# A change to a kernel

A Trainium2 kernel in Tile. Each change is traced through the code before it is run; then its result is given, and at the end why.

## The inputs

From the reference program:

~~~python
kernel_name = 'mk_flamingo_gated_d1_seqx_r8_c1d5ba'
~~~

The reference program's inputs, by name, type and shape:

~~~text
x: float32 [16, 128, 128]
ctx_768: float32 [16, 77, 96]
g_xattn: float32 [1]
g_ffn: float32 [1]
L0_xattn_Wq: float32 [128, 128]
L0_xattn_bq: float32 [128]
L0_xattn_Wkv: float32 [256, 96]
L0_xattn_bkv: float32 [256]
L0_xattn_Wo: float32 [128, 128]
L0_xattn_bo: float32 [128]
L0_ffn_Wg: float32 [4, 128, 4]
L0_ffn_bg: float32 [4, 4]
L0_ffn_W1: float32 [4, 128, 512]
L0_ffn_b1: float32 [4, 512]
L0_ffn_W2: float32 [4, 512, 128]
L0_ffn_b2: float32 [4, 128]
~~~

## The kernel

This version passes the check below. Parts that the changes do not touch are left out, as marked.

~~~python
import math
from contextlib import ExitStack
import concourse.bass as bass
import concourse.tile as tile
from concourse import mybir
from concourse._compat import with_exitstack
from concourse.bass import ds, ts
from concourse.masks import make_identity
F32 = mybir.dt.float32
I32 = mybir.dt.int32
AF = mybir.ActivationFunctionType
ALU = mybir.AluOpType
AX = mybir.AxisListType
PSUM = bass.MemoryType.PSUM
P = 128
NH = 16
DH = 8
EPS = 1e-5
PATH = [(3, 0), (3, 1), (0, 1), (0, 2), (1, 2), (3, 2)]
PAIR_AT = [1, 2, 6, 7, 11, 12]
BORDERS = {(0, 0): (1, 1), (0, 1): (0, 0), (1, 0): (3, 3), (1, 1): (2, 0), (2, 1): (4, 2)}
@with_exitstack
# ... lines 23 to 42 left out
):
    nc = tc.nc
    B, L, D = x.shape
    M, C = ctx_768.shape[1:]
    R, _, E = Wg.shape
    F = W1.shape[2]
    NF = F // P
    BB = 4
    NB = B // BB
    TB = BB * L
# ... lines 53 to 61 left out
        def __getattr__(self, name):
            f = getattr(nc.gpsimd, name)
            return lambda *a, **kw: tc.keep_in_program_order(f(*a, **kw))
    gp = Pinned()
    const = ctx.enter_context(tc.tile_pool(name="const", bufs=1))
    keep = ctx.enter_context(tc.tile_pool(name="keep", bufs=1))
    work = ctx.enter_context(tc.tile_pool(name="work", bufs=2))
    small = ctx.enter_context(tc.tile_pool(name="small", bufs=3))
    p_m = ctx.enter_context(tc.tile_pool(name="p_m", bufs=2, space=PSUM))
    scope = ExitStack()
    p_tr = scope.enter_context(tc.tile_pool(name="p_tr", bufs=2, space=PSUM))
    p_sc = scope.enter_context(tc.tile_pool(name="p_sc", bufs=2, space=PSUM))
    def banks2(name):
        return p_sc.tile([P, 2, 512], F32, tag="sc", name=name)
    def bank_tr(name):
        return p_tr.tile([P, 512], F32, tag="tr", name=name)
    def bank(name):
        return p_m.tile([P, 512], F32, tag="m", name=name)
    x_sb = keep.tile([P, B, D], F32, name="x_sb")
    ctx_sb = keep.tile([M, B, C], F32, name="ctx_sb")
    wkv_n = const.tile([P, 2, C], F32, name="wkv_n")
    wq_n = const.tile([D, D], F32, name="wq_n")
    cols_n = const.tile([E * NF, P], F32, name="cols_n")
    bqc = const.tile([P, 1], F32, name="bqc")
    wkT = const.tile([C + 1, D], F32, name="wkT")
    wvT = const.tile([C + 1, D], F32, name="wvT")
    nc.scalar.dma_start(wkv_n, Wkv.rearrange("(t p) c -> p t c", p=P))
    wg_sb = const.tile([D, R, E], F32, name="wg_sb")
# ... lines 90 to 94 left out
    ident = const.tile([P, P], F32, name="ident")
# ... lines 96 to 108 left out
    NROW = R * E + 2
    row_n = const.tile([1, NROW], F32, name="row_n")
# ... lines 111 to 115 left out
    bo_row = const.tile([1, D], F32, name="bo_row")
    nc.sync.dma_start(bo_row, bo.rearrange("(o d) -> o d", o=1))
    wo_n = const.tile([D, D], F32, name="wo_n")
    nc.sync.dma_start(wo_n, Wo)
    blk = const.tile([P, 2 * D], F32, name="blk")
    zero = const.tile([P, P], F32, name="zero")
    nc.vector.memset(zero, 0.0)
    ones = const.tile([1, P], F32, name="ones")
    nc.vector.memset(ones, 1.0)
    half = const.tile([P, BB], F32, name="half")
    nc.vector.memset(half, -0.5)
    HG = 4
    NG = NH // HG
    GW = HG * DH
    hmask = const.tile([P, HG], F32, name="hmask")
    NHALF = 2
    NT = B // NHALF
    NP = len(PATH)
    CW, ID, RW = 2 * D, 2 * D + E, 2 * D + 8
    rows = [keep.tile([P, NT, RW], F32, name=f"rows{i}") for i in range(NHALF)]
    hot = [keep.tile([P, P], F32, name=f"hot{i}") for i in range(NHALF)]
    GR = 32
    NR = P // GR
    cws = [keep.tile([P, P], F32, name=f"cws{i}") for i in range(NHALF)]
    def row(b, lo, n):
        return rows[b // NT][:, b % NT, lo : lo + n]
    akeep = ctx.enter_context(tc.tile_pool(name="akeep", bufs=1))
    MP = P // 2
    MR = M - MP
    HR = NH // 2
    HP = HG // 2
    vm = [akeep.tile([P, BB, HP * (D + 2 * DH)], F32, name=f"vm{i}") for i in range(2)]
    vr = [akeep.tile([HR * MR, BB, D], F32, name=f"vr{i}") for i in range(2)]
    nc.vector.memset(vm[0], 0.0)
    CT = 2 * MP + HR * MR
    ctxT = [akeep.tile([C + 1, BB, CT], F32, name=f"ctxT{i}") for i in range(2)]
    ctx0 = akeep.tile([C + 1, BB, M], F32, name="ctx0")
    gp.memset(ctx0[C : C + 1, :, :], 1.0)
    one = akeep.tile([P, HP, GW], F32, name="one")
# ... lines 155 to 158 left out
    one_r = akeep.tile([HR * MR, D], F32, name="one_r")
    def fill_left():
        gp.memset(one_r, 1.0)
        for base, sign in ((0, 1), (MR - 1, -1)):
            gp.affine_select(
                out=one_r, in_=one_r, compare_op=ALU.is_ge, fill=0.0, base=base,
                pattern=[[0, 2], [-sign * MR, HR], [0, DH]], channel_multiplier=sign,
            )
    wg_rows = const.tile([P, R, E, D], F32, name="wg_rows")
    W_2, W_B, WW = F, F + NF * D, F + NF * D + NF
    wall = const.tile([P, E, WW], F32, name="wall")
    dram = ctx.enter_context(tc.tile_pool(name="dram", bufs=1, space=bass.MemoryType.DRAM))
    wg_turned = dram.tile([R * E, D], F32, name="wg_turned")
    def load_experts():
        nc.sync.dma_start(wall[:, :, 0:W_2], W1.rearrange("e d f -> d e f"))
        for e in range(E):
            nc.sync.dma_start(
                wall[:, e, W_2:W_B].rearrange("p (c d) -> p c d", d=D),
                W2[e].rearrange("(c p) d -> p c d", p=P),
            )
        for g in range(NR):
            for t in range(2):
                at = g * GR + t * E
                nc.sync.dma_start(blk[at : at + E, ts(t, D)], b2)
    class Norm:
        def __init__(self, n, tag):
            self.mv = small.tile([P, n, 2], F32, tag=f"mv{tag}", name=f"mv{tag}")
            self.rstd = small.tile([P, n], F32, tag=f"rstd{tag}", name=f"rstd{tag}")
            self.n = n
        def stats(self, i, row):
            st = small.tile([P, 6], F32, tag="st", name="st")
            nc.vector.bn_stats(st, row)
            nc.vector.bn_aggr(self.mv[:, i, :], st)
        def scale(self):
            nc.vector.tensor_scalar(self.rstd, self.mv[:, :, 1], EPS, None, ALU.add)
            gp.tensor_tensor(self.rstd, self.rstd, half[:, 0 : self.n], ALU.pow)
        def apply(self, i, dst, row, eng):
            eng.tensor_scalar(
                dst, row, self.mv[:, i, 0:1], self.rstd[:, i : i + 1], ALU.subtract, ALU.mult
            )
    awork = ctx.enter_context(tc.tile_pool(name="awork", bufs=2))
    class SumNorm(Norm):
        def stats(self, i, row):
            mean, sq = self.mv[:, i, 0:1], self.mv[:, i, 1:2]
            junk = awork.tile([P, D], F32, tag="summed", name="summed")
            nc.scalar.activation(junk, row, AF.Identity, scale=1.0 / D, accum_out=mean)
            junk = awork.tile([P, D], F32, tag="summed", name="summed")
            nc.scalar.activation(junk, row, AF.Square, bias=mean, scale=-1.0, accum_out=sq)
        def scale(self):
            gp.tensor_scalar(self.rstd, self.mv[:, :, 1], 1.0 / D, EPS, ALU.mult, ALU.add)
            gp.tensor_tensor(self.rstd, self.rstd, half[:, 0 : self.n], ALU.pow)
    def mm(*args, **kw):
        nc.tensor.matmul(*args, **kw)
    def tp(*args):
        nc.tensor.transpose(*args)
    rows_b = const.tile([P, NROW], F32, name="rows_b")
    bo_b = const.tile([P, D], F32, name="bo_b")
    woT = const.tile([D, D], F32, name="woT")
    tg = const.tile([P, 2], F32, name="tg")
    NX = 6
    NPT = NP * NT
    NK = NPT + NP + 2 * NX
    num_p = const.tile([P, NT], I32, name="num_p")
    num = const.tile([P, NT], F32, name="num")
    edge = const.tile([P, 2, NT], F32, name="edge")
    tie = const.tile([P, E, E], F32, name="tie")
    steps_e = const.tile([P, 2, NP], F32, name="steps_e")
    below = const.tile([P, P], F32, name="below")
    ones_pp = const.tile([P, P], F32, name="ones_pp")
    before = const.tile([P, NK], F32, name="before")
    def routing_constants():
# ... lines 230 to 236 left out
        num_i = const.tile([P, NT], I32, name="num_i")
        g.iota(num_i, pattern=[[1, NT]], base=0, channel_multiplier=0)
        g.tensor_copy(num, num_i)
        edge_i = const.tile([P, 2, NT], I32, name="edge_i")
# ... lines 241 to 260 left out
        keys = const.tile([P, P], F32, name="keys")
        k3 = keys.rearrange("p (c t) -> p c t", t=NT)
        for at in range(E * E):
# ... lines 264 to 270 left out
        cols_k = const.tile([P, NK], F32, name="cols_k")
# ... lines 272 to 285 left out
        key_p = const.tile([P, 1], F32, name="key_p")
        nc.vector.tensor_reduce(key_p, keys, AX.X, ALU.add)
        nc.vector.tensor_scalar(before, cols_k, key_p, None, ALU.is_gt)
    curp = ctx.enter_context(tc.tile_pool(name="curp", bufs=2))
    sorted_rows = [dram.tile([NT * P, RW], F32, name=f"sorted{i}") for i in range(NHALF)]
    GATE_1, GATE_2 = 5, 10
    lgs, plans, loads = {}, {}, {}
    def after(ins, other, why):
        tc.add_manual_dep(
            ins.ins, other.ins.name,
            mybir.DependencyInfo(mybir.DependencyClass.Sync, mybir.DependencyReason.DATA),
            reason=why,
        )
    def advance(steps, n=None):
        while n is None or n > 0:
            try:
                next(steps)
            except StopIteration:
                return
            if n is not None:
                n -= 1
    def turn_rows(h, g, dst):
        ps = bank("ps_c")
        for j in range(BB):
            tp(ps[:, ts(j, P)], rows[h][:, g * BB + j, 0:D], ident)
        nc.scalar.copy(dst, ps)
    def turn_logits(h, g):
        gT = curp.tile([D, TB], F32, tag="gT", name="gT")
        turn_rows(h, g, gT)
        return gT
    def logits(r, gT):
        ps = bank("ps_lg")
        for j in range(BB):
            mm(ps[:, ts(j, E)], gT[:, ts(j, P)], wg_sb[:, r, :], start=True, stop=True)
        return ps
    def add_bg(h, r, g, ps):
        if g == 0:
            lgs[h] = small.tile([P, NT, E], F32, tag="lg", name="lg")
        nc.vector.tensor_tensor(
            lgs[h][:, ts(g, BB), :],
            ps[:, : BB * E].rearrange("p (t e) -> p t e", e=E),
            rows_b[:, ts(r, E)].unsqueeze(1).to_broadcast([P, BB, E]),
            ALU.add,
        )
    prods = {}
    def multiply(h, r, t, behind=None):
        prods[h, t] = work.tile([P, E, D], F32, tag="lp", name="lp", bufs=4)
        ins = gp.tensor_tensor(
            prods[h, t], rows[h][:, t, 0:D].unsqueeze(1).to_broadcast([P, E, D]), wg_rows[:, r],
            ALU.mult,
        )
        if behind is not None:
            after(ins, behind, "one tile for each piece of work")
    def sum_up(h, t):
        if h not in lgs:
            lgs[h] = small.tile([P, NT, E], F32, tag="lg", name="lg")
        nc.vector.tensor_reduce(lgs[h][:, t, :], prods.pop((h, t)), AX.X, ALU.add)
    def add_bg_all(h, r):
        nc.vector.tensor_tensor(
            lgs[h], lgs[h], rows_b[:, ts(r, E)].unsqueeze(1).to_broadcast([P, NT, E]), ALU.add
        )
    def gate(h, eng=nc.vector):
        lg = lgs.pop(h)
        n = NT
        d = small.tile([P, n, E, E], F32, tag="d", name="d")
# ... lines 351 to 360 left out
        top = small.tile([P, n, E], F32, tag="rank", name="rank")
# ... lines 362 to 373 left out
        mx = small.tile([P, n, 1], F32, tag="gmx", name="gmx")
# ... lines 375 to 378 left out
        dm = small.tile([P, n, E], F32, tag="dm", name="dm")
        nc.vector.tensor_tensor(dm, top, lg, ALU.mult)
        yield
        d2 = small.tile([P, n, 1], F32, tag="d2", name="d2")
# ... lines 383 to 392 left out
    def count(h):
        ps = bank("ps_n")
        mm(ps[:, :P], hot[h], ones_pp, start=True, stop=True)
        cnt = small.tile([P, P], F32, tag="cnt", name="cnt")
        nc.scalar.copy(cnt, ps[:, :P])
        return cnt
    def pairs_of(tile):
        return tile[:, NT:].rearrange("p (i n) -> p i n", i=3)[:, :, 0 : 2 * NT]
    def route(h, cnt):
        ps = bank("ps_pos")
        mm(ps[:, :NK], cnt, before, start=True, stop=False)
        mm(
            ps[:, :NPT].rearrange("p (i n) -> p i n", i=3), below, pairs_of(hot[h]),
            start=False, stop=True,
        )
        return ps
    def places(h, ps):
        pm = small.tile([P, NP, NT], F32, tag="pm", name="pm")
# ... lines 411 to 416 left out
        pos = small.tile([P, NT], F32, tag="pos", name="pos")
        nc.vector.tensor_reduce(pos, pm.rearrange("p c t -> p t c"), AX.X, ALU.add)
        pos_i = small.tile([P, NT], I32, tag="pos_i", name="pos_i")
        nc.vector.tensor_scalar(pos_i, pos, 4.0, None, ALU.mult)
        start = small.tile([P, NP + 2 * NX], F32, tag="start", name="start")
        nc.vector.tensor_copy(start, ps[:, NPT:NK])
        return pos_i, start
    def scatter(h, pos_i, t, done, behind):
        ins = nc.gpsimd.indirect_dma_start(
            out=sorted_rows[h],
            out_offset=bass.IndirectOffsetOnAxis(ap=pos_i[:, t : t + 1], axis=0),
            in_=rows[h][:, t, :],
            in_offset=None,
        )
        for other in done:
            tc.declare_no_dep(ins.ins, other.ins.name, reason="rows of their own")
        for ld in loads.get(h, []):
            after(ins, ld, "the rows before were loaded")
        if behind is not None:
            after(ins, behind, "one store for each piece of work")
        done.append(ins)
    def load(h, done):
        loads[h] = []
        for g in range(NT // BB):
            ins = nc.sync.dma_start(
                rows[h][:, ts(g, BB), :],
                sorted_rows[h].rearrange("(t p) w -> p t w", p=P)[:, ts(g, BB), :],
            )
            for st in done:
                after(ins, st, "all rows were stored")
            loads[h].append(ins)
    def plan(h, start):
        v = nc.vector
        n_e = 2 * NT
        nums = small.tile([P, n_e + NX], F32, tag="nums", name="nums")
        z = small.tile([P, NT, NP], F32, tag="z", name="z")
# ... lines 453 to 457 left out
        z2 = small.tile([P, NT, 2, NP], F32, tag="z2", name="z2")
# ... lines 459 to 467 left out
        y = small.tile([P, NX, NT - 1], F32, tag="y", name="y")
# ... lines 469 to 475 left out
        nums_i = small.tile([1, n_e + NX], I32, tag="nums_i", name="nums_i")
        v.tensor_copy(nums_i, nums[0:1, :])
        yield
        act = small.tile([P, 2, NX], F32, tag="act", name="act")
# ... lines 480 to 485 left out
        sel = small.tile([P, n_e, E], F32, tag="sel", name="sel")
# ... lines 487 to 491 left out
        selx = small.tile([P, NX, NT], F32, tag="selx", name="selx")
# ... lines 493 to 502 left out
    def take(h):
        return curp.tile([D, NT * P], F32, tag="curT", name="curT")
    def turn_half(h, g, c):
        turn_rows(h, g, c[:, ts(g, TB)])
    def turn_weights2(h):
        ps = bank("ps_cw")
        tp(ps[:, :P], cws[h], ident)
        cwT = curp.tile([P, P], F32, tag="cwT", name="cwT")
        nc.scalar.copy(cwT, ps[:, :P])
        return cwT
    def biases(cwT):
        pss = []
        for g, ps in enumerate((
            p_h.tile([P, 512], F32, tag="h", name="ps_bh"),
            p_y.tile([P, 512], F32, tag="y", name="ps_by"),
            bank("ps_b2"),
            bank("ps_b2"),
        )):
            at = slice(g * GR, (g + 1) * GR)
            mm(ps[:, : 2 * D], cwT[at, :], blk[at, :], start=True, stop=True)
            pss.append(ps)
        return pss
    def add_biases(h, g, pss):
        at = rows[h][:, ts(g, 2), 0:D]
        nc.vector.tensor_tensor(
            at, at, pss[g][:, : 2 * D].rearrange("p (t d) -> p t d", d=D), ALU.add
        )
    def keep_weights(h):
        nc.vector.tensor_copy(
            cws[h].rearrange("p (g c) -> p g c", c=GR)[:, :, 0 : 2 * E]
            .rearrange("p g (t e) -> p g t e", e=E),
            rows[h][:, :, CW:ID].rearrange("p (g t) e -> p g t e", t=2),
        )
    def piece_weights(h, sel, selx):
        cw = rows[h][:, :, CW:ID]
        w = small.tile([P, NT, 2, E], F32, tag="pw", name="pw")
# ... lines 539 to 542 left out
        pw = small.tile([P, 2 * NT], F32, tag="pws", name="pws")
        nc.vector.tensor_reduce(pw, w.rearrange("p t k e -> p (t k) e"), AX.X, ALU.add)
        wx = small.tile([P, 3, 2, NT], F32, tag="pwx", name="pwx")
# ... lines 546 to 550 left out
        pwx = small.tile([P, NX], F32, tag="pwxs", name="pwxs")
        nc.vector.tensor_reduce(pwx, wx.rearrange("p i j t -> p (i j) t"), AX.X, ALU.add)
        return pw, pwx
    def warm(n):
        ps = banks2("ps_warm")
        for _ in range(n):
            mm(ps[:, 0, :P], zero, zero, start=True, stop=True)
    junk = const.tile([1, 1], F32, name="junk")
    nc.scalar.copy(junk, zero[0:1, 0:1])
    wqT = const.tile([D, D], F32, name="wqT")
    def warm_tr(n):
        ps = bank_tr("ps_warm")
        for _ in range(n):
            mm(ps[:, :P], zero, zero, start=True, stop=True)
    def turn_wkv():
        ps = bank("ps_wkv")
        for t in range(2):
            tp(ps[:C, ts(t, P)], wkv_n[:, t, :], ident)
        for t, w in ((0, wkT), (1, wvT)):
            nc.vector.tensor_copy(
                w[0:C, :].rearrange("c (h d) -> c h d", d=DH),
                ps[:C, : 2 * D].rearrange("c (h t d) -> c t h d", t=2, d=DH)[:, t],
            )
    def turn_wq():
        ps = bank_tr("ps_wq")
        tp(ps[:, :P], wq_n, ident)
        nc.scalar.copy(wqT, ps[:, :P])
    kT = akeep.tile([D, B, M], F32, name="kT")
    qT = [akeep.tile([D, TB], F32, name=f"qT{i}") for i in range(NB)]
    norms = {}
    def norm_of(table, kind, b, n):
        norm = kind(n, f"{n}{kind.__name__[0]}")
        for j in range(n):
            table[b + j] = norm, j
    def stats_x(b):
        norm, j = norms[b]
        norm.stats(j, x_sb[:, b, :])
    def norm_x(b, eng):
        norm, j = norms[b]
        norm.apply(j, row(b, 0, D), x_sb[:, b, :], eng)
    def turn_ctx(i):
        ps = bank("ps_ct")
        for j in range(BB):
            tp(ps[:C, ts(j, M)], ctx_sb[:, i * BB + j, :], ident[:M, :M])
        if i == 0:
            nc.scalar.copy(ctx0[0:C, :, :].rearrange("c b m -> c (b m)"), ps[:C, : BB * M])
        else:
            spread_ctx(
                ctxT[i % 2][0:C, :, :], ps[:C, : BB * M].rearrange("c (b m) -> c b m", m=M)
            )
    def spread_ctx(dst, src):
        for lo, n, m0, m1 in ((0, 2, 0, MP), (2 * MP, HR, MP, M)):
            nc.scalar.copy(
                dst[:, :, lo : lo + n * (m1 - m0)].rearrange("c b (n m) -> c b n m", n=n),
                src[:, :, m0:m1].unsqueeze(2).to_broadcast([src.shape[0], BB, n, m1 - m0]),
            )
    def keys(i):
        ps = bank("ps_k")
        mm(
            ps[:, : BB * M].rearrange("d (b m) -> d b m", m=M), wkT,
            ctxT[i % 2][:, :, MP : MP + M] if i else ctx0, start=True, stop=True,
        )
        nc.scalar.copy(kT[:, ts(i, BB), :].rearrange("d b m -> d (b m)"), ps[:, : BB * M])
    xnTs = {}
    def turn_x(i, lo=0, hi=BB):
        ps = bank("ps_xt")
        for j in range(lo, hi):
            tp(ps[:, ts(j, P)], row(i * BB + j, 0, D), ident)
        at = slice(lo * P, hi * P)
        xnTs[i] = awork.tile([P, TB], F32, tag="xnT", name="xnT")
        nc.scalar.copy(xnTs[i][:, at], ps[:, at])
    def queries(i, lo=0, hi=BB):
        ps = bank("ps_q")
        at = slice(lo * P, hi * P)
        mm(ps[:, at], wqT, xnTs.pop(i)[:, at], start=True, stop=True)
        nc.scalar.activation(qT[i][:, at], ps[:, at], AF.Identity, bias=bqc)
    pss_v = {}
    def values(i, done=True):
        ps = pss_v[i] = bank("ps_v")
        for j in range(BB):
            mm(ps[:, ts(j, D)], ctxT[i % 2][:, j, 0 : 2 * MP], wvT, start=True, stop=True)
        if done:
            for j in range(BB):
                values_done(i, j, nc.scalar.copy)
    def values_done(i, j, copy):
        for k in range(2):
            copy(
                vm[i % 2][ts(k, MP), j, :]
                .rearrange("m (j n) -> m j n", j=HP)[:, :, k * DH : k * DH + D]
                .rearrange("m j (g n) -> m j g n", g=NG)[:, :, :, 0:DH],
                pss_v[i][ts(k, MP), ts(j, D)]
                .rearrange("m (g j k d) -> m k j g d", g=NG, j=HP, k=2)[:, k],
            )
    def values_left(i):
        ps = bank("ps_vr")
        for j in range(BB):
            mm(
                ps[: HR * MR, ts(j, D)], ctxT[i % 2][:, j, 2 * MP : CT], wvT,
                start=True, stop=True,
            )
        v = ps[: HR * MR, :].rearrange("m (b d) -> m b d", d=D)
        if i == 0:
            return v
        left = awork.tile([HR * MR, BB, D], F32, tag="left", name="left", bufs=1)
        nc.scalar.copy(left, v)
        values_left_done(i, left, gp)
    def values_left_done(i, v, eng):
        eng.tensor_tensor(
            vr[i % 2], v, one_r.unsqueeze(1).to_broadcast([HR * MR, BB, D]), ALU.mult
        )
    def spread_keys(b, eng=gp):
        km = awork.tile([D, HG, M], F32, tag="km", name="km")
        eng.tensor_tensor(
            km,
            kT[:, b, :].unsqueeze(1).to_broadcast([D, HG, M]),
            hmask.unsqueeze(2).to_broadcast([D, HG, M]),
            ALU.mult,
        )
        return km
    beats = []
    def scores(b, km):
        q = qT[b // BB][:, ts(b % BB, L)]
        scs = []
        for u in range(2):
            sc = banks2("sc")
            for g in range(2):
                at = slice((2 * u + g) * GW, (2 * u + g + 1) * GW)
                mm(
                    sc[:, g, : HG * M],
                    q[at, :],
                    km[at, :, :].rearrange("d h m -> d (h m)"),
                    start=True,
                    stop=True,
                )
            scs.append(sc)
        return scs
    def weights(scs, then=None):
        ex = awork.tile([P, NH * M], F32, tag="ex", name="ex")
        left = ex[:, NH * MP :].rearrange("l (h m) -> l h m", m=MR)
        d = awork.tile([P, NH, M], F32, tag="d", name="d", bufs=1)
        for u, sc in enumerate(scs):
            sv = sc[:, :, : HG * M].rearrange("l g (h m) -> l g h m", m=M)
            mx = small.tile([P, 2, HG], F32, tag="mx", name="mx")
            beats.append(nc.vector.tensor_reduce(mx, sv, AX.X, ALU.max))
            if u and then:
                then()
            nc.vector.tensor_tensor(
                d[:, ts(u, HR), :].rearrange("l (g h) m -> l g h m", h=HG),
                sv,
                mx.unsqueeze(3).to_broadcast([P, 2, HG, M]),
                ALU.subtract,
            )
            nc.scalar.activation(
                ex[:, ts(u, HR * MP)].rearrange("l (h m) -> l h m", m=MP),
                d[:, ts(u, HR), 0:MP], AF.Exp, scale=1.0 / math.sqrt(DH),
            )
        nc.scalar.activation(left, d[:, :, MP:M], AF.Exp, scale=1.0 / math.sqrt(DH))
        return ex
    def turn_weights(ex, exT, u):
        ps = bank_tr("ps_tr")
        if u < 2:
            for j in range(HR // 2):
                tp(ps[:, ts(j, L)], ex[:, ts(u * HR // 2 + j, 2 * MP)], ident)
            nc.scalar.copy(exT[:, ts(u, TB)], ps)
        else:
            for j in range(2):
                at = NH * MP + j * HR * MR
                tp(ps[: HR * MR, ts(j, L)], ex[:, at : at + HR * MR], ident)
            nc.scalar.copy(exT[: HR * MR, 2 * TB :], ps[: HR * MR, : 2 * L])
    def attend(b, exT):
        ps = bank("ps_av")
        i, j = b // BB % 2, b % BB
        for w in range(2):
            for k in range(HP + 1):
                for g in range(NG):
                    at = slice(g * GW, (g + 1) * GW)
                    if k < HP:
                        v = vm[i][:, j, k * D + g * GW : k * D + (g + 1) * GW]
                        weights, lo = one[:, k, :] if w == 0 else v, (g * HP + k) * L
                        moving = exT[:, lo : lo + L]
                    else:
                        weights = one_r[:, at] if w == 0 else vr[i][:, j, at]
                        lo = 2 * TB + g // 2 * L
                        moving = exT[: HR * MR, lo : lo + L]
                    mm(ps[at, ts(w, L)], weights, moving, start=(k == 0), stop=(k == HP))
        return ps
    def over_sums(ps):
        rs = awork.tile([D, L], F32, tag="rs", name="rs")
        nc.vector.reciprocal(rs, ps[:, 0:L])
        oT = awork.tile([D, L], F32, tag="oT", name="oT")
        beats.append(nc.vector.tensor_tensor(oT, ps[:, ts(1, L)], rs, ALU.mult))
        return oT
    def put_out(b, oT, bank):
        ps = bank("ps_o")
        mm(ps[:, :D], oT, woT, start=True, stop=True)
        nc.vector.scalar_tensor_tensor(
            row(b, D, D), ps[:, :D], tg[:, 0:1], x_sb[:, b, :],
            ALU.mult, ALU.add,
        )
    norms0 = Norm(1, "b"), Norm(1, "c"), Norm(BB - 2, "d")
    norms0[0].stats(0, x_sb[:, 0, :])
    norms0[0].scale()
    nc.vector.tensor_reduce(
        hmask, ident.rearrange("p (g k d) -> p k g d", k=HG, d=DH), AX.XY, ALU.add
    )
    fill_left()
    warm(6)
    norms0[0].apply(0, row(0, 0, D), x_sb[:, 0, :], nc.vector)
    turn_wkv()
    turn_ctx(0)
    warm_tr(1)
    turn_wq()
    turn_x(0, 0, 1)
    warm_tr(2)
    norms0[1].stats(0, x_sb[:, 1, :])
    norms0[1].scale()
    keys(0)
    warm_tr(1)
    queries(0, 0, 1)
    warm_tr(3)
    for j in range(2, BB):
        norms0[2].stats(j - 2, x_sb[:, j, :])
    norms0[2].scale()
    kms = {0: spread_keys(0, nc.vector), 1: spread_keys(1)}
    norms0[1].apply(0, row(1, 0, D), x_sb[:, 1, :], nc.vector)
    scs = scores(0, kms.pop(0))
    spread_ctx(ctxT[0], ctx0)
    turn_x(0, 1, 2)
    warm_tr(2)
    queries(0, 1, 2)
    values(0, False)
    left0 = values_left(0)
    warm_tr(3)
    ex = {0: weights(scs, lambda: values_done(0, 0, nc.scalar.copy))}
    values_left_done(0, left0, nc.vector)
    for j in range(1, BB):
        values_done(0, j, nc.vector.tensor_copy)
    for j in range(2, BB):
        norms0[2].apply(j - 2, row(j, 0, D), x_sb[:, j, :], gp)
    gp.memset(ctxT[1][C : C + 1, :, :], 1.0)
    gp.memset(blk, 0.0)
    load_experts()
    wgT = const.tile([R * E, D], F32, name="wgT")
    spread = {}
    def spread_rows():
        ps = spread[0] = bank_tr("ps_rows")
        mm(ps[:, :NROW], ones, row_n, start=True, stop=True)
        mm(ps[:, ts(1, D)], ones, bo_row, start=True, stop=True)
        tp(ps[:, 32 : 32 + E * NF], cols_n, ident[: E * NF, : E * NF])
        tp(ps[:, ts(2, D)], wo_n, ident)
        tp(ps[: R * E, ts(3, D)], wg_sb.rearrange("d r e -> d (r e)"), ident)
    def rows_done():
        ps = spread.pop(0)
        nc.vector.tensor_copy(rows_b, ps[:, :NROW])
        nc.scalar.activation(tg, rows_b[:, R * E : NROW], AF.Tanh)
# ... lines 806 to 811 left out
        )
        gp.tensor_scalar(bo_b, bo_b, tg[:, 0:1], None, ALU.mult)
        nc.sync.dma_start(wg_turned, wgT)
        nc.sync.dma_start(
            wg_rows.rearrange("p r e d -> p (r e) d"), wg_turned.unsqueeze(0).to_broadcast([P, R * E, D])
        )
    def residual(i):
        gp.tensor_tensor(
            x_sb[:, ts(i, BB), :], x_sb[:, ts(i, BB), :],
            bo_b.unsqueeze(1).to_broadcast([P, BB, D]), ALU.add,
        )
    norms1 = {}
    def stats_x1(b):
        norm, j = norms1[b]
        norm.stats(j, row(b, D, D))
        if j == norm.n - 1:
            norm.scale()
    def norm_x1(b, eng):
        norm, j = norms1[b]
        norm.apply(j, row(b, 0, D), row(b, D, D), eng)
    for b, kind, n in (
        (0, SumNorm, 4), (4, Norm, 3), (7, Norm, 1), (8, SumNorm, 4), (12, SumNorm, 2), (14, Norm, 2)
    ):
        norm_of(norms1, kind, b, n)
    for b, kind, n in ((4, Norm, 2), (6, SumNorm, 2), (8, Norm, 4), (12, SumNorm, 4)):
        norm_of(norms, kind, b, n)
    by_sums = [b for b in range(B) if type(norms1[b][0]) is SumNorm]
    extra = {b: [] for b in range(B)}
    early = {b: [] for b in range(B)}
    amid = {b: [] for b in range(B)}
    behind = {b: [] for b in range(B)}
    amid_exp = {b: [] for b in range(B)}
    constants = routing_constants()
    def spread_more():
        kms[3] = spread_keys(3)
    extra[0] += [
        lambda: turn_x(0, 2, BB), lambda: turn_ctx(1), spread_rows, lambda: queries(0, 2, BB)
    ]
    extra[1] += [lambda: keys(1)]
    amid[0] += [rows_done]
    behind[0] += [spread_more, lambda: residual(0)]
    amid[0] += [
        lambda: stats_x(6), lambda: stats_x(4), lambda: stats_x(5), lambda: norms[4][0].scale()
    ]
    behind[0] += [lambda: norm_x(4, gp), lambda: norm_x(5, gp)]
    extra[1] += [lambda: stats_x(7)]
    behind[1] += [lambda: norms[6][0].scale(), lambda: norm_x(6, gp), lambda: norm_x(7, gp), lambda: gp.memset(vm[1], 0.0)]
    extra[2] += [lambda: values_left(1), lambda: turn_x(1)]
    amid[2] += [lambda: queries(1)]
    extra[3] += [lambda: values(1)]
    behind[1] += [lambda: advance(constants, 1)]
    early[2] += [lambda: advance(constants, 2)]
    for b in (2, 5, 6):
        behind[b] += [lambda: advance(constants, 1)]
    for b, j in ((1, 8), (2, 9), (2, 10), (3, 11)):
        behind[b] += [lambda j=j: stats_x(j)]
    for b, j in ((6, 12), (7, 13), (8, 14), (8, 15)):
        amid_exp[b] += [lambda j=j: stats_x(j)]
    for i in range(2, NB):
        b = (i - 1) * BB
        at = b + i - 2
        behind[at - 1] += [
            lambda b=b: norms[b + BB][0].scale(), lambda b=b: norm_x(b + BB, gp),
            lambda b=b: norm_x(b + BB + 1, gp),
        ]
        early[at] += [lambda b=b: norm_x(b + BB + 2, gp), lambda b=b: norm_x(b + BB + 3, gp)]
        extra[b] += [lambda i=i: turn_ctx(i)]
        extra[b + 1] += [lambda i=i: keys(i), lambda i=i: values_left(i)]
        early[b + 2] += [lambda i=i: turn_x(i)]
        extra[b + 2] += [lambda i=i: queries(i)]
        extra[b + 3] += [lambda i=i: values(i)]
    for i in range(1, NB):
        extra[i * BB - 1] += [lambda i=i: residual(i)]
    for b in by_sums:
        if b < 13:
            amid_exp[b + 2] += [lambda b=b: stats_x1(b)]
    for b, js in ((5, (0, 1)), (6, (2, 3)), (7, (4, 5, 6))):
        behind[b] += [lambda j=j: norm_x1(j, gp) for j in js]
    behind[8] += [lambda: norm_x1(7, nc.vector)]
    early[B - 1] += [lambda j=j: norm_x1(j, gp) for j in range(8, 12)]
    first, stores = {}, []
    def turned0(g):
        first["gT"] = turn_logits(0, g)
    def logits0(g):
        first["lg"] = logits(0, first["gT"])
    def logits0_done(g):
        add_bg(0, 0, g, first["lg"])
    def gate0():
        first["gate"] = gate(0, gp)
        advance(first["gate"], GATE_1)
    def counted0():
        first["cnt"] = count(0)
    def routed0():
        first["ps"] = route(0, first["cnt"])
    def placed0():
        first["pos"], start = places(0, first["ps"])
        first["plan"] = plan(0, start)
    def stored0(t):
        scatter(0, first["pos"], t, stores, beats[-1])
    early[7] += [lambda: turned0(0)]
    behind[7] += [lambda: logits0(0), lambda: logits0_done(0)]
    extra[9] += [lambda: turned0(1)]
    amid[9] += [lambda: logits0(1), lambda: logits0_done(1)]
    behind[9] += [gate0]
    behind[10] += [counted0, lambda: advance(first["gate"], GATE_2 - GATE_1)]
    extra[11] += [lambda: advance(first["gate"], 1)]
    behind[11] += [lambda: advance(first["gate"]), routed0, placed0, lambda: stored0(0)]
    stores_at = {(12, 0): 1, (12, 1): 2, (12, 2): 3, (13, 0): 4, (13, 1): 5, (13, 2): 6, (14, 0): 7}
    for b in range(12, 15):
        behind[b] += [lambda: advance(first["plan"], 5)]
    def number(nums_i, i, n, top):
        return nc.values_load_multi_w_load_instructions(
            nums_i[0:1, i : i + n], engines=[mybir.EngineType.DVE], min_val=0, max_val=top,
            skip_runtime_bounds_check_because="a sum of at most one number in that range",
        )[1]
# ... lines 927 to 930 left out
    NU = len(units)
    AHEAD = 4
    state = {}
    pieces = {}
    def bring(p, i):
        h = p % NHALF
        kind, k = units[i]
        c, nums_i = state[p]["c"], state[p]["nums"]
        if kind == "tile":
            (e,) = number(nums_i, k, 1, E - 1)
            wb = work.tile([P, WW], F32, tag="wb", name="wb", bufs=AHEAD + 1)
# ... lines 942 to 944 left out
        else:
            (t,) = number(nums_i, 2 * NT + 2 * k[0] + k[1], 1, NT - 1)
            wb = wall[:, k[0] + k[1], :]
            moving = work.tile([D, P], F32, tag="cx", name="cx", bufs=len(BORDERS))
# ... lines 949 to 954 left out
    def begin():
        advance(first["plan"])
        sel, selx, nums_i = plans.pop(0)
        state[0] = {"c": take(0), "nums": nums_i, "sel": (sel, selx)}
        for i in range(AHEAD):
            bring(0, i)
    extra[B - 1] += [begin]
    o = {}
    for b in range(B):
        if b + 2 < B and b + 2 not in kms:
            kms[b + 2] = spread_keys(b + 2)
        exT = awork.tile([P, 2 * TB + 2 * L], F32, tag="exT", name="exT")
        turn_weights(ex[b], exT, 0)
        for f in early[b]:
            f()
        if b + 1 < B:
            scs = scores(b + 1, kms.pop(b + 1))
        turn_weights(ex[b], exT, 1)
        turn_weights(ex.pop(b), exT, 2)
        for f in extra[b]:
            f()
        def put_before(b=b):
            if b:
                put_out(b - 1, o.pop(b - 1), bank_tr)
            for f in amid_exp[b]:
                f()
        if b + 1 < B:
            ex[b + 1] = weights(scs, put_before)
        else:
            put_before()
        if b and b - 1 not in by_sums:
            stats_x1(b - 1)
        ps_av = attend(b, exT)
        if b == B - 1:
            nc.scalar.activation(junk, zero[0:1, 0:1], AF.Gelu_apprx_tanh)
            stats_x1(13)
            turn_half(0, 0, state[0]["c"])
            for j in (12, 13):
                norm_x1(j, gp)
        for f in amid[b]:
            f()
        o[b] = over_sums(ps_av)
        for f in behind[b]:
            f()
        n = len(beats)
        for k in range(3):
            if (b, k) in stores_at:
# ... lines 1002 to 1005 left out
    p_h = ctx.enter_context(tc.tile_pool(name="p_h", bufs=3, space=PSUM))
    p_y = ctx.enter_context(tc.tile_pool(name="p_y", bufs=3, space=PSUM))
    out_rows = out.rearrange("b l d -> (b l) d")
    stored = []
    def first_layer(pc):
        wb, moving, at = pc
        ps = p_h.tile([P, 512], F32, tag="h", name="ps_h")
        hT = work.tile([P, NF, P], F32, tag="hT", name="hT", bufs=4)
        for fc in range(NF):
            mm(ps[:, ts(fc, P)], wb[:, ts(fc, P)], moving, start=True, stop=True)
        for fc in range(NF):
            nc.scalar.activation(
                hT[:, fc, :], ps[:, ts(fc, P)], AF.Gelu_apprx_tanh,
                bias=wb[:, W_B + fc : W_B + fc + 1],
            )
        return hT
    def second_layer(pc, hT, w):
        wb, moving, at = pc
        y = p_y.tile([P, 512], F32, tag="y", name="ps_y")[:, 0:D]
        for fc in range(NF):
            mm(
                y, hT[:, fc, :], wb[:, W_2 + fc * D : W_2 + (fc + 1) * D],
                start=(fc == 0), stop=(fc == NF - 1),
            )
        return nc.vector.scalar_tensor_tensor(at, y, w, at, ALU.mult, ALU.add)
    def gated(h, t):
        res = work.tile([P, D], F32, tag="res", name="res", bufs=4)
        nc.vector.scalar_tensor_tensor(
            res, rows[h][:, t, 0:D], tg[:, 1:2], rows[h][:, t, D : 2 * D], ALU.mult, ALU.add
        )
        return res
    def finish(h, t, id_i, res=None):
        if res is None:
            res = gated(h, t)
        ins = nc.gpsimd.indirect_dma_start(
            out=out_rows,
            out_offset=bass.IndirectOffsetOnAxis(ap=id_i[:, t : t + 1], axis=0),
            in_=res,
            in_offset=None,
        )
        for other in stored:
            tc.declare_no_dep(ins.ins, other.ins.name, reason="rows of their own")
        stored.append(ins)
    late = []
    sums = []
    def phase(p, first_mid=()):
# ... lines 1052 to 1056 left out
        for i, f in enumerate(first_mid):
            mid[i].append(f)
        if r == R - 1:
            id_i = small.tile([P, NT], I32, tag="id_i", name="id_i")
            nc.vector.tensor_copy(id_i, rows[h][:, :, ID])
        def at(where, i):
            def put(f):
                where[i].append(f)
                return f
            return put
        at(mid, 0 if p else 1)(lambda: turn_half(h, 1, state[p]["c"]))
        @at(mid, 6)
        def _():
            v["cwT"] = turn_weights2(h)
        @at(mid, 10)
        def _():
            v["pss"] = biases(v["cwT"])
            add_biases(h, 0, v["pss"])
            add_biases(h, 1, v["pss"])
        at(mid, 11)(lambda: add_biases(h, 2, v["pss"]))
        at(mid, 12)(lambda: add_biases(h, 3, v["pss"]))
        if ro < R:
            s = 1 if p else 2
            if p:
                @at(post, 0)
                def _():
                    multiply(o, ro, NT - 1)
                    if (o, NT - 2) in prods:
                        sum_up(o, NT - 2)
                @at(post, s)
                def _():
                    sum_up(o, NT - 1)
                    add_bg_all(o, ro)
                    v["gate"] = gate(o)
                    advance(v["gate"], GATE_1)
            else:
                @at(mid, 0)
                def _():
                    v["gT"] = turn_logits(o, 0)
                @at(mid, 1)
                def _():
                    add_bg(o, ro, 0, logits(ro, v["gT"]))
                @at(mid, s)
                def _():
                    v["gT"] = turn_logits(o, 1)
                @at(mid, s + 1)
                def _():
                    v["lg"] = logits(ro, v["gT"])
                @at(post, s + 1)
                def _():
                    add_bg(o, ro, 1, v["lg"])
                    v["gate"] = gate(o)
                    advance(v["gate"], GATE_1)
            at(post, s + 2)(lambda: advance(v["gate"], GATE_2 - GATE_1))
            at(post, s + 3)(lambda: advance(v["gate"]))
            @at(mid, s + 3)
            def _():
                v["cnt"] = count(o)
            @at(mid, s + 4)
            def _():
                v["pos"] = route(o, v["cnt"])
            @at(post, s + 4)
            def _():
                v["pos_i"], start = places(o, v["pos"])
                v["done"] = []
                scatter(o, v["pos_i"], 0, v["done"], None)
                v["plan"] = plan(o, start)
            for t in range(1, NT):
                @at(post, s + 4 + t)
                def _(t=t):
                    scatter(o, v["pos_i"], t, v["done"], sums[-1])
                    if t == NT - 1:
                        load(o, v["done"])
            for i in range(s + 6, s + 12):
                at(post, i)(lambda: advance(v["plan"], 2))
            @at(post, s + 12)
            def _():
                advance(v["plan"])
                state[p + 1] = {"c": take(o), "nums": plans[o][2]}
            at(mid, NU - 2)(lambda: turn_half(o, 0, state[p + 1]["c"]))
            @at(post, NU - 1)
            def _():
                sel, selx, _ = plans.pop(o)
                state[p + 1]["w"] = piece_weights(o, sel, selx)
                keep_weights(o)
        if r < R - 1:
            if p:
# ... lines 1144 to 1146 left out
                ):
                    at(post, i)(lambda t=t: multiply(h, r + 1, t))
                    at(post, k)(lambda t=t: sum_up(h, t))
            else:
                for t in range(NT - 1):
                    at(post, 13 + t)(lambda t=t: multiply(h, r + 1, t, sums[-1]))
                    if t < NT - 2:
                        at(post, 15 + t)(lambda t=t: sum_up(h, t))
        for i, u in enumerate(units):
            pc = pieces.pop((p, i))
            hT = first_layer(pc)
            for f in mid[i]:
                f()
            while late:
                late.pop()()
            for f in post[i]:
                f()
# ... lines 1164 to 1166 left out
            def second(pc=pc, hT=hT, i=i, kind=u[0], k=u[1]):
                if kind == "border":
                    k = 2 * k[0] + k[1]
                w = state[p]["w"][kind == "border"][:, k : k + 1]
                if i == NU - 1 and r == R - 1:
                    second_layer((pc[0], pc[1], v["res"]), hT, v["w"])
                    finish(h, NT - 1, id_i, v["res"])
                    return
                sums.append(second_layer(pc, hT, w))
                if r == R - 1:
                    n = i - NT - len(BORDERS)
                    done = {-1: 0, 0: 1, 1: 4, 2: 2, 3: 5, 4: 3, 5: 6}
                    if n in done:
                        finish(h, done[n], id_i)
                    elif i == NU - 2:
                        v["res"] = gated(h, NT - 1)
                        v["w"] = small.tile([P, 1], F32, tag="wl", name="wl")
# ... lines 1184 to 1186 left out
                        )
            late.append(second)
    def put_last():
        put_out(B - 1, o.pop(B - 1), bank)
        stats_x1(B - 1)
        state[0]["w"] = piece_weights(0, *state[0].pop("sel"))
        keep_weights(0)
    def norm_last():
        for b in (14, 15):
            norm_x1(b, nc.vector)
# ... lines 1197 to 1200 left out
_INS = [
# ... lines 1202 to 1205 left out
_OUTS = [((16, 128, 128), "float32")]
def kernel(**inputs):
# ... lines 1208 to 1214 left out
    for name in _INS:
        a = _np.ascontiguousarray(inputs[name])
        arrays[f"in_{name}_dram"] = a
        args.append(nc.dram_tensor(f"in_{name}_dram", a.shape, _mybir.dt.from_np(a.dtype), kind="ExternalInput").ap())
    for i, (shape, dtype) in enumerate(_OUTS):
        dt = _mybir.dt.from_np(_np.dtype(dtype))
        args.append(nc.dram_tensor(f"out_{i}_dram", shape, dt, kind="ExternalOutput").ap())
# ... lines 1222 to 1227 left out
~~~

## The check

Each version is built for the chip and then run in the instruction-level simulator with its race detector on. The run must end, and the outputs must be finite and agree with the reference within bounds. A version can fail by a data race, a semaphore race, a deadlock, NaN or inf, wrong values, a read of memory that it has not written, or a refusal by the build. The simulator fills memory that was never written with NaN and refuses most reads of bytes that still belong to an earlier tile. Tile gives a tile its slot at its first write; tiles of one tag take their slots in the order in which the code first writes them, while other ready work may be reordered; a deadlock over slots is found when the kernel is built.

## Change 1, to the kernel above

~~~diff
--- before.py
+++ after.py
@@ -579,7 +579,7 @@
     qT = [akeep.tile([D, TB], F32, name=f"qT{i}") for i in range(NB)]
     norms = {}
     def norm_of(table, kind, b, n):
-        norm = kind(n, f"{n}{kind.__name__[0]}")
+        norm = kind(n, f"{len(table)}_{b}")
         for j in range(n):
             table[b + j] = norm, j
     def stats_x(b):
@@ -588,29 +588,32 @@
     def norm_x(b, eng):
         norm, j = norms[b]
         norm.apply(j, row(b, 0, D), x_sb[:, b, :], eng)
-    def turn_ctx(i):
+    def turn_ctx(i, put=None):
         ps = bank("ps_ct")
         for j in range(BB):
             tp(ps[:C, ts(j, M)], ctx_sb[:, i * BB + j, :], ident[:M, :M])
+        src = ps[:C, : BB * M].rearrange("c (b m) -> c b m", m=M)
         if i == 0:
-            nc.scalar.copy(ctx0[0:C, :, :].rearrange("c b m -> c (b m)"), ps[:C, : BB * M])
+            nc.scalar.copy(ctx0[0:C, :, :], src)
+        elif put:
+            put(lambda: spread_ctx(ctxT[i % 2][0:C, :, :], src))
         else:
-            spread_ctx(
-                ctxT[i % 2][0:C, :, :], ps[:C, : BB * M].rearrange("c (b m) -> c b m", m=M)
-            )
+            spread_ctx(ctxT[i % 2][0:C, :, :], src)
     def spread_ctx(dst, src):
         for lo, n, m0, m1 in ((0, 2, 0, MP), (2 * MP, HR, MP, M)):
             nc.scalar.copy(
                 dst[:, :, lo : lo + n * (m1 - m0)].rearrange("c b (n m) -> c b n m", n=n),
                 src[:, :, m0:m1].unsqueeze(2).to_broadcast([src.shape[0], BB, n, m1 - m0]),
             )
-    def keys(i):
+    def keys(i, put=None):
         ps = bank("ps_k")
         mm(
             ps[:, : BB * M].rearrange("d (b m) -> d b m", m=M), wkT,
             ctxT[i % 2][:, :, MP : MP + M] if i else ctx0, start=True, stop=True,
         )
-        nc.scalar.copy(kT[:, ts(i, BB), :].rearrange("d b m -> d (b m)"), ps[:, : BB * M])
+        def done():
+            nc.scalar.copy(kT[:, ts(i, BB), :].rearrange("d b m -> d (b m)"), ps[:, : BB * M])
+        put(done) if put else done()
     xnTs = {}
     def turn_x(i, lo=0, hi=BB):
         ps = bank("ps_xt")
@@ -619,29 +622,32 @@
         at = slice(lo * P, hi * P)
         xnTs[i] = awork.tile([P, TB], F32, tag="xnT", name="xnT")
         nc.scalar.copy(xnTs[i][:, at], ps[:, at])
-    def queries(i, lo=0, hi=BB):
+    def queries(i, lo=0, hi=BB, put=None):
         ps = bank("ps_q")
         at = slice(lo * P, hi * P)
         mm(ps[:, at], wqT, xnTs.pop(i)[:, at], start=True, stop=True)
-        nc.scalar.activation(qT[i][:, at], ps[:, at], AF.Identity, bias=bqc)
+        def done():
+            nc.scalar.activation(qT[i][:, at], ps[:, at], AF.Identity, bias=bqc)
+        put(done) if put else done()
     pss_v = {}
-    def values(i, done=True):
+    def values(i, put=None):
         ps = pss_v[i] = bank("ps_v")
         for j in range(BB):
             mm(ps[:, ts(j, D)], ctxT[i % 2][:, j, 0 : 2 * MP], wvT, start=True, stop=True)
-        if done:
-            for j in range(BB):
-                values_done(i, j, nc.scalar.copy)
-    def values_done(i, j, copy):
-        for k in range(2):
-            copy(
-                vm[i % 2][ts(k, MP), j, :]
-                .rearrange("m (j n) -> m j n", j=HP)[:, :, k * DH : k * DH + D]
-                .rearrange("m j (g n) -> m j g n", g=NG)[:, :, :, 0:DH],
-                pss_v[i][ts(k, MP), ts(j, D)]
-                .rearrange("m (g j k d) -> m k j g d", g=NG, j=HP, k=2)[:, k],
-            )
-    def values_left(i):
+        if put:
+            put(lambda: values_done(i, nc.scalar.copy))
+    def values_done(i, copy):
+        src = pss_v.pop(i).rearrange("m (b g j k d) -> m j k b g d", b=BB, g=NG, j=HP, k=2)
+        dst = vm[i % 2].rearrange("m b (j n) -> m j b n", j=HP)
+        for j in range(HP):
+            for k in range(2):
+                at = ts(k, MP)
+                copy(
+                    dst[at, j, :, k * DH : k * DH + D]
+                    .rearrange("m b (g n) -> m b g n", g=NG)[:, :, :, 0:DH],
+                    src[at, j, k],
+                )
+    def values_left(i, put=None):
         ps = bank("ps_vr")
         for j in range(BB):
             mm(
@@ -651,9 +657,11 @@
         v = ps[: HR * MR, :].rearrange("m (b d) -> m b d", d=D)
         if i == 0:
             return v
-        left = awork.tile([HR * MR, BB, D], F32, tag="left", name="left", bufs=1)
-        nc.scalar.copy(left, v)
-        values_left_done(i, left, gp)
+        def done():
+            left = awork.tile([HR * MR, BB, D], F32, tag="left", name="left", bufs=1)
+            nc.scalar.copy(left, v)
+            values_left_done(i, left, gp)
+        put(done) if put else done()
     def values_left_done(i, v, eng):
         eng.tensor_tensor(
             vr[i % 2], v, one_r.unsqueeze(1).to_broadcast([HR * MR, BB, D]), ALU.mult
@@ -778,13 +786,12 @@
     turn_x(0, 1, 2)
     warm_tr(2)
     queries(0, 1, 2)
-    values(0, False)
+    values(0)
     left0 = values_left(0)
     warm_tr(3)
-    ex = {0: weights(scs, lambda: values_done(0, 0, nc.scalar.copy))}
+    ex = {0: weights(scs)}
     values_left_done(0, left0, nc.vector)
-    for j in range(1, BB):
-        values_done(0, j, nc.vector.tensor_copy)
+    values_done(0, nc.vector.tensor_copy)
     for j in range(2, BB):
         norms0[2].apply(j - 2, row(j, 0, D), x_sb[:, j, :], gp)
     gp.memset(ctxT[1][C : C + 1, :, :], 1.0)
@@ -830,10 +837,13 @@
         norm, j = norms1[b]
         norm.apply(j, row(b, 0, D), row(b, D, D), eng)
     for b, kind, n in (
-        (0, SumNorm, 4), (4, Norm, 3), (7, Norm, 1), (8, SumNorm, 4), (12, SumNorm, 2), (14, Norm, 2)
+        (0, SumNorm, 1), (1, Norm, 1), (2, SumNorm, 1), (3, Norm, 1), (4, Norm, 3), (7, Norm, 1),
+        (8, SumNorm, 4), (12, SumNorm, 2), (14, Norm, 2),
     ):
         norm_of(norms1, kind, b, n)
-    for b, kind, n in ((4, Norm, 2), (6, SumNorm, 2), (8, Norm, 4), (12, SumNorm, 4)):
+    for b, kind, n in (
+        (4, Norm, 2), (6, SumNorm, 2), (8, Norm, 4), (12, SumNorm, 2), (14, Norm, 2)
+    ):
         norm_of(norms, kind, b, n)
     by_sums = [b for b in range(B) if type(norms1[b][0]) is SumNorm]
     extra = {b: [] for b in range(B)}
@@ -858,33 +868,37 @@
     behind[1] += [lambda: norms[6][0].scale(), lambda: norm_x(6, gp), lambda: norm_x(7, gp), lambda: gp.memset(vm[1], 0.0)]
     extra[2] += [lambda: values_left(1), lambda: turn_x(1)]
     amid[2] += [lambda: queries(1)]
-    extra[3] += [lambda: values(1)]
+    copies = []
+    put = copies.append
+    extra[3] += [lambda: values(1, put)]
     behind[1] += [lambda: advance(constants, 1)]
     early[2] += [lambda: advance(constants, 2)]
-    for b in (2, 5, 6):
+    early[3] += [lambda: advance(constants, 1)]
+    for b in (5, 6):
         behind[b] += [lambda: advance(constants, 1)]
-    for b, j in ((1, 8), (2, 9), (2, 10), (3, 11)):
+    for b, j in ((1, 8), (2, 9), (2, 10), (3, 11), (6, 14), (7, 15)):
         behind[b] += [lambda j=j: stats_x(j)]
-    for b, j in ((6, 12), (7, 13), (8, 14), (8, 15)):
+    for b, j in ((6, 12), (8, 13)):
         amid_exp[b] += [lambda j=j: stats_x(j)]
     for i in range(2, NB):
         b = (i - 1) * BB
         at = b + i - 2
+        if i == NB - 1:
+            behind[at - 1] += [lambda b=b: norms[b + BB + 2][0].scale()]
         behind[at - 1] += [
             lambda b=b: norms[b + BB][0].scale(), lambda b=b: norm_x(b + BB, gp),
             lambda b=b: norm_x(b + BB + 1, gp),
         ]
         early[at] += [lambda b=b: norm_x(b + BB + 2, gp), lambda b=b: norm_x(b + BB + 3, gp)]
-        extra[b] += [lambda i=i: turn_ctx(i)]
-        extra[b + 1] += [lambda i=i: keys(i), lambda i=i: values_left(i)]
+        extra[b] += [lambda i=i: turn_ctx(i, put)]
+        extra[b + 1] += [lambda i=i: keys(i, put if i < NB - 1 else None), lambda i=i: values_left(i, put)]
         early[b + 2] += [lambda i=i: turn_x(i)]
-        extra[b + 2] += [lambda i=i: queries(i)]
-        extra[b + 3] += [lambda i=i: values(i)]
+        extra[b + 2] += [lambda i=i: queries(i, put=put)]
+        extra[b + 3] += [lambda i=i: values(i, put)]
     for i in range(1, NB):
         extra[i * BB - 1] += [lambda i=i: residual(i)]
-    for b in by_sums:
-        if b < 13:
-            amid_exp[b + 2] += [lambda b=b: stats_x1(b)]
+    for b, at in ((0, 2), (2, 4), (8, 10), (9, 12), (10, 13), (11, 13), (12, 14)):
+        amid_exp[at] += [lambda b=b: stats_x1(b)]
     for b, js in ((5, (0, 1)), (6, (2, 3)), (7, (4, 5, 6))):
         behind[b] += [lambda j=j: norm_x1(j, gp) for j in js]
     behind[8] += [lambda: norm_x1(7, nc.vector)]
@@ -976,8 +990,9 @@
         def put_before(b=b):
             if b:
                 put_out(b - 1, o.pop(b - 1), bank_tr)
-            for f in amid_exp[b]:
+            for f in copies + amid_exp[b]:
                 f()
+            copies.clear()
         if b + 1 < B:
             ex[b + 1] = weights(scs, put_before)
         else:
~~~

### Trace

1. The hunks in order.
- `norm_of`: the tag suffix becomes `{len(table)}_{b}`, for `mv…` and `rstd…` in `small`.
- `turn_ctx`, `keys`, `queries`, `values`, `values_left`: each can hand its copy out of the p_m bank to `put`. `turn_ctx(0)` copies with a 3-D view.
- `values_done`: loops over (j of HP, k) across all four batches, not per batch. It pops `pss_v`.
- Start: `values(0)`; all of `values_done(0)` on VectorE after `values_left_done`.
- `norms1` and `norms` are split differently; `by_sums` changes.
- Schedule: `copies`/`put`; one constants step moves from `behind[2]` to `early[3]`; the `stats_x` and `stats_x1` places move; one more `scale` is added.
- `put_before` runs `copies + amid_exp[b]` and clears `copies`.

2. Do two Norm objects now share a tag? For `norms1`, the table length at each call equals b: `0_0, 1_1, 2_2, 3_3, 4_4, 7_7, 8_8, 12_12, 14_14`. `norms` starts at 4 with an empty table: `0_4, 2_6, 4_8, 8_12, 10_14`. `norms0` uses b, c, d. All are distinct, so no norm tile waits for another's slot. In SBUF, more tags of at most 32 bytes with three slots each grow the use by a small amount; the full total cannot be formed.

3. Is the new view in `values_done` the same mapping? Source: a [128, 512] tile split as b=4, g=4, j=2, k=2 leaves d=8, since 4·4·2·2·8=512. `src[at, j, k]` is [64, 4, 4, 8] with column b·128+g·32+j·16+k·8+d. Destination: vm is [128, 4, 288], split in j=2, n=144; the slice k·8 to k·8+128 splits in g=4, n=32, of which 0:8 is kept. That gives [64, 4, 4, 8] at b·288+j·144+k·8+g·32+d. The removed code at (j=b, k) wrote exactly that set: its inner j and g dims are the same. Head (g, j, k) lands at the same element. Partition starts are 0 and 64, and there are three free dims as before. ScalarE and VectorE may both read PSUM, and the output is fp32 SBUF.

4. The start. `values(0)` has put None, so only its matmuls run, and `pss_v[0]` holds one p_m bank. `left0` holds the other. `weights(scs)` takes no p_m bank and `warm_tr` takes tr. `values_left_done` and `values_done(0, …)` then read both on VectorE. The next p_m tile is in `extra[0]`, so no request for a third bank precedes a release. `attend(0)` reads vm[0] after this, and its zeros come from `nc.vector.memset(vm[0], 0.0)`. In `turn_ctx(0)` both sides are [C, BB, M].

5. Do the deferred copies starve p_m (two slots)? Pending tiles, by trip:
- b=3: `values(1, put)`, one pending.
- b=4: `turn_ctx(2, put)`, one.
- b=5: `keys(2, put)` and `values_left(2, put)`, two; nothing else in `extra[5]` takes a p_m bank, `put_out` uses `bank_tr`, and `attend(5)` comes after `put_before`.
- b=6: `turn_x(2)` copies at once, then `queries` pends.
- b=7: `turned0(0)` copies at once in `early[7]`, then `values(2)` pends.
- b=8: `turn_ctx(3)`, one.
- b=9: `keys(3, None)` copies at once, `values_left(3)` pends, and `turned0(1)`, appended later, takes a third tile. The `keys` bank is already free in program order. This is the case that `put if i < NB - 1 else None` guards.
- b=10 and 11: one each.
The previous `ps_av` is always released by `over_sums` in the earlier trip. In `amid[9]`, `ps_av` and the logits bank make two, with the vr bank released in `put_before`. Every release precedes the demand for it, so no cycle over slots is found.

6. Can a copy be dropped or run twice? `copies + amid_exp[b]` builds a new list, the functions in it never append, and `clear` follows. `put_before` runs on every trip. The closures bind the function argument i and the local `ps`/`src`. The later `def put(f)` is local to `at` in `phase`, so it does not rebind this `put`.

7. Does each reader still come after its delayed writer?
- ctxT[0] is written at b=4, and `keys(2)` reads it at 5. ctxT[1] is written at 8 and read at 9; its older reader `values(1)` issued at 3.
- kT block 2 is written at 5; `spread_keys(8)` runs at the top of 6. Block 3 is written at 9; `spread_keys(12)` runs at 10.
- qT[2] is written at 6; `scores(8)` is in 7. qT[3] is written at 10; `scores(12)` is in 11.
- vm[1] is written at 3 before `attend(3)`, which reads vm[0]; `attend(4)` wants vm[1]. vm[0] is written at 7 while `attend(7)` reads vm[1]. vm[1] is written at 11 while `attend(11)` reads vm[0].
- vr[0] is written at 5 with `attend(4..7)` on vr[1]; vr[1] at 9 with `attend(8..11)` on vr[0].
The memset of vm[1] in `behind[1]` precedes `values_done(1)` in 3. The `left` tile (bufs=1) is read by a gp operation issued directly after its write.

8. Are the statistics of `norms` complete before their scales? 4 and 5 in `amid[0]`, with the scale after them. 6 in `amid[0]` and 7 in `extra[1]`, scale in `behind[1]`. 8 in `behind[1]`, 9 and 10 in `behind[2]`, 11 in `behind[3]`, appended ahead of the scale in that list. 12 in `amid_exp[6]`, 13 in `amid_exp[8]`, 14 in `behind[6]`, 15 in `behind[7]`; both scales are in `behind[8]`. `norm_x(14)` and `norm_x(15)` run in `early[9]`, after `norms[14].scale`. `residual(3)` changes x_sb only at `extra[11]`, later than all of these.

9. And of `norms1`? by_sums = 0, 2, 8 to 13. The explicit list gives 0@2, 2@4, 8@10, 9@12, 10@13, 11@13, 12@14, and 13 is done at b=15. The plain rule gives 1@2, 3@4, 4@5, 5@6, 6@7, 7@8, 14@15, and 15 comes in `put_last`. Row b, D is written by `put_out(b)` in trip b+1, before its statistic each time; in the same trip `put_out` comes first. The group 8..11 ends on 11, so `j == norm.n - 1` scales after all four. Consumers: `norm_x1` 0,1 at 5; 2,3 at 6; 4 to 6 at 7, after 6's scale; 7 at 8; 8 to 11 in `early[15]`; 12,13 at 15, after `stats_x1(13)`; 14,15 in `norm_last`, after `put_last`. None is early. SumNorm with n=1 is only a narrower slice of `half`.

10. Constants generator: 1+2+1+1+1 steps, six as before and in the same order, one of them a little later. Its body is partly left out. `count` and `route`, which use its results, come at b=10 and 11.

11. Engines and collisions: all moved instructions are Tile-tracked, with no dependency removed by hand. ScalarE and VectorE touches of one bank stay ordered, because `declare_no_dep` names only scatters. The pinned gp order follows program order, in which every producer is earlier.

12. Weighing. No fault was met. The riskiest place is p_m at b=9, closed by `put if i < NB - 1 else None`; next is the vm copy, closed by the index sum of step 3. What remains is the unseen lines and the small growth in SBUF. The forecast is that the version passes.

Verdict before the run: it passes the check (chance of passing: 88 in 100).

### Result

The version passed the check. It also gave the right result on a Trainium2 chip.

## Why change 1 passed

A near version deadlocked:

~~~text
DeadlockException: Deadlock detected!
Tile ps_c_1291 (needed by I-1292, InstMatmult from kernel.py::213) is waiting for a slot of tag 'm' of pool 'p_m' (bufs=2); all of that tag's slots are held by ps_k_1283, ps_vr_1285.
If the tiles on a line above must be live at the same time, raise bufs= for their tag or give some of them another tag.
  line 1237, in kernel: with _tile.TileContext(nc) as tc:
~~~

From that version to this one:

~~~diff
--- before.py
+++ after.py
@@ -892,5 +892,5 @@
         early[at] += [lambda b=b: norm_x(b + BB + 2, gp), lambda b=b: norm_x(b + BB + 3, gp)]
         extra[b] += [lambda i=i: turn_ctx(i, put)]
-        extra[b + 1] += [lambda i=i: keys(i, put), lambda i=i: values_left(i, put)]
+        extra[b + 1] += [lambda i=i: keys(i, put if i < NB - 1 else None), lambda i=i: values_left(i, put)]
         early[b + 2] += [lambda i=i: turn_x(i)]
         extra[b + 2] += [lambda i=i: queries(i, put=put)]
~~~

The tight place is pool `p_m`, two slots under tag `m`. A copy handed to `put` is emitted only in `put_before`, after all of `extra[b]`, so its bank stays held until then.

In trip 9, `extra[9]` runs `keys(3, …)`, then `values_left(3, put)`, then `turned0(1)`, which was appended later and takes `ps_c` through `turn_rows`. With `put if i < NB - 1 else None`, `NB` is 4, so at i=3 `keys` copies its bank at once. Only `ps_vr` is pending, and `ps_c` gets the other slot.

The near version had `keys(i, put)`. Its message fits: `ps_c_1291` waits for tag `m` while "all of that tag's slots are held by ps_k_1283, ps_vr_1285". The copies that would free them are emitted later on ScalarE, whose order the kernel pins with `tc.manual_schedule`, so they stand behind the copy of `ps_c`, which itself needs the third slot. The slot count is in the code and message.

In trip 5 `keys(2, put)` and `values_left(2, put)` also hold both banks, but `extra[5]` has no third request. `put_out` there uses `bank_tr`, and `attend(5)` follows the copies.

The trace in hindsight. Step 5 decided it: it counted pending banks by trip, found `turned0(1)` as the third tile in trip 9, and named the guard. The near run confirms exactly those three tiles. Steps 10 and 12 lean on left-out lines: the body of `routing_constants` and the SBUF total, which step 2 says cannot be formed. The pass settles both for this build: the space sufficed and the later constants step did no harm. The correct chip result, reported apart from the simulator, agrees.

To carry over. When a change postpones the copies that free PSUM tiles, count for each trip the tiles of that tag still pending plus every later request before the postponed copies are emitted, including requests appended to the same list elsewhere, and compare with `bufs`.
